# A change to a kernel

A Trainium2 kernel in Tile for eight cores. Each change is traced through the code before it is run; then its result is given, and at the end why.

## The inputs

From the reference program:

~~~python
kernel_name = 'mk_xattn_ffn_d1_seqx_r2_80f759'
_drawn_inputs = setup_float32
def setup_float32(seed: int=0):
    np.random.seed(seed)
    _w = jnp.asarray
    def _rec_inputs():
        import jax
        import jax.numpy as jnp
        _rk = jax.random.key(0)
        x = -0.000125 + 0.9999 * jax.random.normal(jax.random.fold_in(_rk, 1), (8, 100, 512), jnp.float32)
        _lenS = 100 - jax.random.randint(jax.random.fold_in(_rk, 7), (8,), 0, max(1, 100 // 4) + 1, jnp.int32)
        _lenS2 = 722 - jax.random.randint(jax.random.fold_in(_rk, 8), (8,), 0, max(1, 722 // 4) + 1, jnp.int32)
        _ctx_1024P = jax.random.normal(jax.random.fold_in(_rk, 11), (8, 16, 512), jnp.float32)
        _ctx_1024c = jax.random.dirichlet(jax.random.fold_in(_rk, 511), 0.3 * jnp.ones((16,), jnp.float32), (8, 722))
        _ctx_1024t = jnp.einsum('bsk,bkd->bsd', _ctx_1024c, _ctx_1024P)
        _ctx_1024t = _ctx_1024t * jax.lax.rsqrt(jnp.mean(jnp.square(_ctx_1024t)) + 1e-12) * 0.953939
        ctx_1024 = -1.78809e-06 + 0.0312453 * (_ctx_1024t + 0.3 * jax.random.normal(jax.random.fold_in(_rk, 611), (8, 722, 512), jnp.float32))
        return (x, ctx_1024)
    x, ctx_1024 = _rec_inputs()
    def _L0_xattn_setup():
        import jax, jax.numpy as jnp
        import numpy as np
        E, T, H, F = (16, 1024, 512, 2048)
        key = jax.random.key(0)
        kx, k1, k2, k3 = jax.random.split(key, 4)
        s = 1.0 / np.sqrt(H)
        return {'x': jax.random.normal(kx, (E, T, H), dtype=jnp.float32), 'w1': jax.random.normal(k1, (E, F, H), dtype=jnp.float32) * s, 'v1': jax.random.normal(k2, (E, F, H), dtype=jnp.float32) * s, 'w2': jax.random.normal(k3, (E, F, H), dtype=jnp.float32) * s}
    _L0_xattn_all = _L0_xattn_setup()
    _L0_xattn_in = {k: v for k, v in _L0_xattn_all.items() if k in ()}
    del _L0_xattn_all
    def _L0_ffn_setup():
        import jax, jax.numpy as jnp
        import numpy as np
        B, S, D, F, E = (2, 1024, 512, 1024, 16)
        key = jax.random.key(0)
        k = jax.random.split(key, 4)
        scale1 = float(np.sqrt(2.0 / D))
        scale2 = float(np.sqrt(2.0 / F))
        return {'h': jax.random.normal(k[0], (B, S, D), dtype=jnp.float32), 'router_w': jax.random.normal(k[1], (D, E), dtype=jnp.float32) * (1.0 / np.sqrt(D)), 'w1': jax.random.normal(k[2], (E, D, F), dtype=jnp.float32) * scale1, 'b1': jnp.zeros((E, F), dtype=jnp.float32), 'w2': jax.random.normal(k[3], (E, F, D), dtype=jnp.float32) * scale2, 'b2': jnp.zeros((E, D), dtype=jnp.float32)}
    _L0_ffn_all = _L0_ffn_setup()
    _L0_ffn_in = {k: v for k, v in _L0_ffn_all.items() if k in ('router_w', 'w1', 'b1', 'w2', 'b2')}
    del _L0_ffn_all
    return {'x': x, 'ctx_1024': ctx_1024, 'L0_ffn_router_w': _L0_ffn_in['router_w'], 'L0_ffn_w1': _L0_ffn_in['w1'], 'L0_ffn_b1': _L0_ffn_in['b1'], 'L0_ffn_w2': _L0_ffn_in['w2'], 'L0_ffn_b2': _L0_ffn_in['b2']}
def setup_float32(seed=0):
    import zlib
    import numpy as np
    out = dict(_drawn_inputs(seed))
    spreads = {'L0_ffn_b1': (0.0, 0.416), 'L0_ffn_b2': (0.0, 0.407)}
    factors = {}
    for name, (base, spread) in spreads.items():
        noise = np.random.default_rng([zlib.crc32(name.encode()), seed]).standard_normal(out[name].shape)
        drawn = base * np.exp(spread * noise) if base else spread * noise
        out[name] = jnp.asarray(drawn.astype(out[name].dtype))
    for name, factor in factors.items():
        out[name] = (out[name] * factor).astype(out[name].dtype)
    return out
def setup_inputs():
    return {k: jnp.asarray(v).astype(jnp.bfloat16) for k, v in setup_float32(0).items()}
~~~

## The kernel

This version passes the check below.

~~~python
import concourse.bass as bass
from concourse import mybir
from concourse.expressions import smax, smin
from concourse.replica_groups import get_cc_xor_peer_info
BF = mybir.dt.bfloat16
F32 = mybir.dt.float32
U32 = mybir.dt.uint32
I32 = mybir.dt.int32
ACT = mybir.ActivationFunctionType
ALU = mybir.AluOpType
AX = mybir.AxisListType
ET = mybir.EngineType
G = [list(range(8))]
MESH = ("core_a", "core_b", "hbm")
T, D, S, E, F = 100, 512, 722, 16, 1024
NB = 8
CAP = 256
W = CAP - 2
ROUND = 128
MORE = -(-(NB * T - W) // ROUND)
XW = T + E + 1
def input_shard_spec():
    return {
        "x": (MESH, None, None),
        "ctx_1024": (MESH, None, None),
        "L0_ffn_w1": (MESH, None, None),
        "L0_ffn_b1": (MESH, None),
        "L0_ffn_w2": (MESH, None, None),
    }
def kernel(tc, ins, outs):
    nc = tc.nc
    x, ctx = ins["x"], ins["ctx_1024"]
    rw, w1, b1 = ins["L0_ffn_router_w"], ins["L0_ffn_w1"], ins["L0_ffn_b1"]
    w2, b2 = ins["L0_ffn_w2"], ins["L0_ffn_b2"]
    out = outs[0]
    SB = [min(128, S - 128 * j) for j in range(6)]
    PE, AC, DV = ET.PE, ET.Activation, ET.DVE
    with tc.sbuf_pool(name="sb", bufs=1) as pool, tc.psum_pool(name="ps", bufs=1) as psp, \
            tc.manual_schedule(engines={PE, AC, DV, ET.Pool}):
        def sb(shape, dt, name):
            return pool.tile(shape, dt, name=name)
        def ps(shape, dt, name, bank):
            return psp.tile(shape, dt, name=name, tag=f"b{bank}")
        x_sb = sb([T, D], BF, "x_sb")
        nc.sync.dma_start(out=x_sb[:], in_=x[0])
        xw = sb([128, 4, XW], BF, "xw")
        ctx_sb = sb([128, 6, D], BF, "ctx_sb")
        cf = ctx[0]
        nc.vector.memset(xw[:, :, T + E:], 1.0)
        nc.scalar.dma_start(out=ctx_sb[:, 0:2, :], in_=cf[0:256].rearrange("(q p) d -> p q d", p=128))
        nc.sync.dma_start(out=ctx_sb[:, 2:4, :], in_=cf[256:512].rearrange("(q p) d -> p q d", p=128))
        nc.scalar.dma_start(out=ctx_sb[:, 4, :], in_=cf[512:640])
        rw_sb = sb([128, 4, E], BF, "rw_sb")
        nc.sync.dma_start(out=rw_sb[:], in_=rw[:, :].rearrange("(k p) e -> p k e", p=128))
        nc.sync.dma_start(out=ctx_sb[0:82, 5, :], in_=cf[640:722])
        w1_sb = sb([128, 2, 4, F], BF, "w1_sb")
        w2_sb = sb([128, 2, 8, D], BF, "w2_sb")
        b1_r = sb([16, 128], BF, "b1_r")
        b1_sb = sb([1, 2, F], BF, "b1_sb")
        b2_sb = sb([128, D], BF, "b2_sb")
        zero = sb([128, 512], BF, "zero")
        nc.vector.memset(zero[:], 0.0)
        ones = sb([128, CAP], BF, "ones")
        nc.vector.memset(ones[:], 1.0)
        ones32 = sb([T, 128], F32, "ones32")
        nc.vector.memset(ones32[:], 1.0)
        mhalf = sb([T, 1], F32, "mhalf")
        nc.vector.memset(mhalf[:], -0.5)
        qinc = sb([128, 2 * NB + 1], F32, "qinc")
        nc.vector.memset(qinc[:, 0:1], 1.0)
        qs = sb([128, NB], F32, "qs")
        nc.vector.memset(qs[:], 0.0)
        ohT = sb([128, T], BF, "ohT")
        nc.vector.memset(ohT[:], 0.0)
        nc.vector.memset(b2_sb[:], 0.0)
        ctxT = sb([128, 6, 4, 128], BF, "ctxT")
        nc.vector.memset(ctxT[:, 5, :, SB[5]:], 0.0)
        warm_in = sb([128, 1], F32, "warm_in")
        nc.vector.memset(warm_in[:], 0.0)
        dummy = sb([128, 1], F32, "dummy")
        nc.scalar.activation(out=dummy[:], in_=warm_in[:], func=ACT.Gelu_apprx_tanh)
        ident = sb([128, 128], BF, "ident")
        nc.gpsimd.affine_select(out=ident[:], in_=ones[:, :128], pattern=[[-1, 128]], compare_op=ALU.is_equal,
                                fill=0.0, base=0, channel_multiplier=1)
        tri = sb([T, T], BF, "tri")
        nc.gpsimd.affine_select(out=tri[:], in_=ones[:T, :T], pattern=[[1, T]], compare_op=ALU.is_gt,
                                fill=0.0, base=0, channel_multiplier=-1)
        iota_i = sb([128, CAP], I32, "iota_i")
        xall = [sb([128, NB, 256], BF, f"xall{i}") for i in range(2)]
        for i in range(2):
            nc.sync.dma_start(out=xall[i][96:].rearrange("p (a b) f -> p a (b f)", a=4), in_=zero[96:].unsqueeze(1).to_broadcast([32, 4, 512]))
        for e in range(2):
            for i in range(2):
                nc.sync.dma_start(out=w1_sb[:, e, :, i * 512:(i + 1) * 512],
                                  in_=w1[e, :, i * 512:(i + 1) * 512].rearrange("(k p) f -> p k f", p=128))
        nc.sync.dma_start(out=b2_sb[0:E, :], in_=b2[:, :])
        iota0 = sb([T, E], F32, "iota0")
        iotab = sb([128, CAP], BF, "iotab")
        iotac = sb([T, ROUND], BF, "iotac")
        def pool_setup():
            nc.gpsimd.iota(iota_i[:], pattern=[[1, CAP]], base=0, channel_multiplier=0)
            nc.gpsimd.tensor_copy(iota0[:], iota_i[:T, :E])
            nc.gpsimd.tensor_scalar(out=iotab[:], in0=iota_i[:], scalar1=1.0, scalar2=None, op0=ALU.add)
            nc.gpsimd.memset(iotab[:, W:], -1.0)
            nc.gpsimd.tensor_scalar(out=iotac[:], in0=iota_i[:T, :ROUND], scalar1=1.0, scalar2=None, op0=ALU.add)
        pool_setup()
        def ln_stats(srcs, name):
            st = sb([T, len(srcs), 6], F32, name + "_st")
            for i, src in enumerate(srcs):
                nc.vector.bn_stats(out=st[:, i], in_=src)
            mv = sb([T, 2], F32, name + "_mv")
            nc.vector.bn_aggr(out=mv[:], in_=st[:].rearrange("p a b -> p (a b)"))
            ve = sb([T, 1], F32, name + "_ve")
            nc.vector.tensor_scalar(out=ve[:], in0=mv[:, 1:2], scalar1=1e-5, scalar2=None, op0=ALU.add)
            rstd = sb([T, 1], F32, name + "_rstd")
            pw = nc.gpsimd.tensor_tensor(out=rstd[:], in0=ve[:], in1=mhalf[:], op=ALU.pow)
            nm = sb([T, 1], F32, name + "_nm")
            nc.vector.tensor_scalar(out=nm[:], in0=mv[:, 0:1], scalar1=-1.0, scalar2=None, op0=ALU.mult)
            return mv, rstd, nm, pw
        def warm(n, bank, cols=256):
            z = ps([128, cols], F32, "z", bank)
            for _ in range(n):
                nc.tensor.matmul(z[:], lhsT=zero[:, :128], rhs=zero[:, :cols], start=True, stop=True)
        warm(10, 7)
        xT_ps = ps([128, 4, T], BF, "xT_ps", 3)
        for k in range(4):
            nc.tensor.transpose(xT_ps[:, k], x_sb[:, k * 128:(k + 1) * 128], ident[:T, :T])
        nc.scalar.copy(xw[:, :, :T], xT_ps[:])
        mv1, rstd1, nm1, pw1 = ln_stats([x_sb[:]], "l1")
        nc.sync.dma_start(out=b1_r[:], in_=b1[:, :].rearrange("e (c p) -> (e c) p", p=128))
        nc.sync.dma_start(out=b1_sb[:], in_=b1[:, :].rearrange("(o e) f -> o e f", o=1))
        dg = sb([T, 2, T], F32, "dg")
        nc.vector.tensor_scalar(out=dg[:, 0], in0=ident[:T, :T], scalar1=nm1[:], scalar2=None, op0=ALU.mult)
        mc = sb([128, 2 * T], F32, "mc")
        csn = sb([T, E], F32, "csn")
        x1_ps = [ps([128, 2, XW], F32, f"x1_ps{p}", (4, 5, 3)[p]) for p in range(2)]
        t32 = sb([128, 6, T], F32, "t32")
        g32 = sb([128, 6, T], F32, "g32")
        h = sb([128, 6, T], BF, "h")
        c32 = sb([128, 6, E + 1], F32, "c32")
        chl = sb([128, 6, 2, E + 1], BF, "chl")
        def ctx_t(j, copy):
            n = SB[j]
            tp = ps([128, 4, 128], BF, "tp", j % 3)
            for k in range(4):
                nc.tensor.transpose(tp[:, k, :n], ctx_sb[:n, j, k * 128:(k + 1) * 128], ident[:n, :n])
            copy(ctxT[:, j, :, :n], tp[:, :, :n])
        def mm1(j):
            for k in range(4):
                nc.tensor.matmul(x1_ps[j // 2][:, j % 2], lhsT=ctxT[:, j, k], rhs=xw[:, k], start=(k == 0), stop=(k == 3))
        def act1(p, eng):
            xp, s = x1_ps[p], slice(2 * p, 2 * p + 2)
            for i in range(2):
                nc.vector.scalar_tensor_tensor(out=t32[:, 2 * p + i], in0=mc[:, :T], scalar=xp[:, i, T + E:], in1=xp[:, i, :T],
                                               op0=ALU.mult, op1=ALU.add)
            mrb = mc[:, T:2 * T].unsqueeze(1).to_broadcast([128, 2, T])
            nc.vector.tensor_tensor(out=t32[:, s], in0=t32[:, s], in1=mrb, op=ALU.mult)
            nc.scalar.copy(c32[:, s], xp[:, :, T:])
            nc.scalar.copy(chl[:, s, 0], xp[:, :, T:])
            nc.scalar.activation(out=g32[:, s], in_=t32[:, s], func=ACT.Gelu_apprx_tanh)
            nc.gpsimd.tensor_tensor(out=chl[:, s, 1], in0=c32[:, s], in1=chl[:, s, 0], op=ALU.subtract)
            eng.tensor_tensor(out=h[:, s], in0=t32[:, s], in1=g32[:, s], op=ALU.mult)
        def mm2(p):
            for i in range(2):
                j, n = 2 * p + i, SB[2 * p + i]
                for l in range(2):
                    nc.tensor.matmul(lg_ps, lhsT=h[:n, j], rhs=chl[:n, j, l], start=False, stop=(j == 5 and l == 1))
                nc.tensor.matmul(x2_ps, lhsT=h[:n, j], rhs=ctx_sb[:n, j], start=False, stop=(j == 5))
        vcopy, scopy = nc.vector.tensor_copy, nc.scalar.copy
        nc.vector.tensor_scalar(out=dg[:, 1], in0=ident[:T, :T], scalar1=rstd1[:], scalar2=None, op0=ALU.mult)
        ctx_t(0, scopy)
        ctx_t(1, vcopy)
        ctx_t(2, scopy)
        nc.vector.tensor_copy(xw[:, :, T:T + E], rw_sb[:])
        mc_ps = ps([128, 2 * T], F32, "mc_ps", 3)
        nc.tensor.matmul(mc_ps[:], lhsT=ones32[:], rhs=dg[:], start=True, stop=True)
        nc.vector.tensor_copy(mc[:], mc_ps[:])
        mm1(0)
        mm1(1)
        ctx_t(3, scopy)
        ctx_t(4, scopy)
        mm1(2)
        ctx_t(5, scopy)
        act1(0, nc.gpsimd)
        mm1(3)
        act1(1, nc.gpsimd)
        cs_ps = ps([T, E], F32, "cs_ps", 6)
        for k in range(4):
            nc.tensor.matmul(cs_ps[:], lhsT=ones[:, :T], rhs=xw[:, k, T:T + E], start=(k == 0), stop=(k == 3))
        x2_ps = ps([T, D], F32, "x2_ps", 0)[:]
        nc.tensor.matmul(x2_ps, lhsT=ident[:T, :T], rhs=x_sb[:], start=True, stop=False)
        x1_ps.append(ps([128, 2, XW], F32, "x1_ps2", 3))
        mm1(4)
        mm1(5)
        lg_ps = ps([T, E + 1], F32, "lg_ps", 4)[:]
        for k in range(4):
            nc.tensor.matmul(lg_ps, lhsT=xw[:, k, :T], rhs=xw[:, k, T:], start=(k == 0), stop=False)
        act1(2, nc.vector)
        nc.scalar.activation(out=dummy[:], in_=warm_in[:], func=ACT.Gelu)
        nc.vector.tensor_scalar(out=csn[:], in0=cs_ps[:], scalar1=-1.0 / D, scalar2=None, op0=ALU.mult)
        mm2(0)
        mm2(1)
        mm2(2)
        oall = sb([T, NB, 2], BF, "oall")
        with tc.collective(replica_groups=G, shared_outs=[oall[:], xall[0][:T], xall[1][:T]], sems=5, stream="o") as cc:
            nm2 = sb([T, 1], F32, "nm2")
            nc.vector.tensor_scalar(out=nm2[:], in0=lg_ps[:, E:], scalar1=-1.0 / D, scalar2=None, op0=ALU.mult)
            lg = sb([T, E], F32, "lg")
            nc.vector.scalar_tensor_tensor(out=lg[:], in0=csn[:], scalar=lg_ps[:, E:], in1=lg_ps[:, :E], op0=ALU.mult, op1=ALU.add)
            sq = sb([T, D], BF, "sq")
            ss = sb([T, 1], F32, "ss")
            nc.scalar.activation(out=sq[:], in_=x2_ps, func=ACT.Square, bias=nm2[:], accum_out=ss[:])
            mx = sb([T, 8], F32, "mx")
            nc.vector.max(mx[:], lg[:])
            mi = sb([T, 8], U32, "mi")
            nc.vector.max_index(mi[:], mx[:], lg[:])
            mif = sb([T, 1], F32, "mif")
            nc.vector.tensor_copy(mif[:], mi[:, 0:1])
            oh = sb([T, E], BF, "oh")
            nc.vector.tensor_scalar(out=oh[:], in0=iota0[:], scalar1=mif[:], scalar2=None, op0=ALU.is_equal)
            var2 = sb([T, 1], F32, "var2")
            nc.gpsimd.tensor_scalar(out=var2[:], in0=ss[:], scalar1=1.0 / D, scalar2=1e-5, op0=ALU.mult, op1=ALU.add)
            rstd2 = sb([T, 1], F32, "rstd2")
            nc.gpsimd.tensor_tensor(out=rstd2[:], in0=var2[:], in1=mhalf[:], op=ALU.pow)
            xn2 = [sb([T, 128], BF, f"xn2{k}") for k in range(4)]
            shift = sb([T, 1], F32, "shift")
            for k in range(2):
                nc.vector.tensor_scalar(out=xn2[k][:], in0=x2_ps[:, k * 128:(k + 1) * 128], scalar1=nm2[:], scalar2=rstd2[:],
                                        op0=ALU.add, op1=ALU.mult)
                if k == 0:
                    nc.vector.tensor_tensor(out=shift[:], in0=nm2[:], in1=rstd2[:], op=ALU.mult)
            for k in range(2, 4):
                nc.scalar.activation(out=xn2[k][:], in_=x2_ps[:, k * 128:(k + 1) * 128], func=ACT.Identity, scale=rstd2[:], bias=shift[:])
            incs = [cc.remote_dma_broadcast_einops(oall[:], oh[:].rearrange("p (s e) -> p s e", s=8), remote_sem=cc.sems[0],
                                                   rearrange="R p S e -> S p R e")]
            xk = [xall[k // 2][:T, :, (k % 2) * 128:(k % 2 + 1) * 128] for k in range(4)]
            for k in range(4):
                incs.append(cc.remote_dma_broadcast_einops(xk[k], xn2[k][:], remote_sem=cc.sems[1 + k], repeat="R p f -> S p R f"))
            for sem, inc, dst in zip(cc.sems, incs, [oall[:]] + xk):
                cc.wait_inc(sem, inc, acquire=[dst])
        part = [sb([128, NB, T], BF, f"part{i}") for i in range(4)]
        yr = [sb([128, NB, T], BF, f"yr{i}") for i in range(4)]
        fall = [sb([T, NB, 256], BF, f"fall{i}") for i in range(2)]
        fin = [sb([T, 256], BF, f"fin{i}") for i in range(2)]
        with tc.collective(replica_groups=G, shared_outs=[t[:] for t in yr + fall], sems=6, stream="r") as cc:
            z = sb([T, 1], F32, "z")
            nc.vector.tensor_scalar(out=z[:], in0=mx[:, 0:1], scalar1=rstd2[:], scalar2=0.5, op0=ALU.mult, op1=ALU.mult)
            th = sb([T, 1], F32, "th")
            gated = nc.scalar.activation(out=th[:], in_=z[:], func=ACT.Tanh)
            def after_tokens(dma):
                tc.add_manual_dep(dma.ins, gated.ins.name,
                                  mybir.DependencyInfo(mybir.DependencyClass.Sync, mybir.DependencyReason.DATA),
                                  reason="the tokens leave first")
            for i in range(2):
                for e in range(2):
                    after_tokens(nc.sync.dma_start(out=w2_sb[:, e, :, i * 256:(i + 1) * 256],
                                                   in_=w2[e, :, i * 256:(i + 1) * 256].rearrange("(k p) f -> p k f", p=128)))
            ovf = sb([128, 4, NB * T], BF, "ovf")
            after_tokens(nc.sync.dma_start(out=ovf[:].rearrange("p c (h t) -> p (c h) t", h=2),
                                           in_=zero[:, :4 * T].unsqueeze(1).to_broadcast([128, 8, 4 * T])))
            b1T = sb([128, 16], F32, "b1T")
            bt_ps = ps([128, 16 + T], BF, "bt_ps", 5)
            nc.tensor.transpose(bt_ps[:, :16], b1_r[:], ident[:16, :16])
            nc.tensor.transpose(bt_ps[:E, 16:], oh[:], ident[:T, :T])
            nc.scalar.copy(b1T[:], bt_ps[:, :16])
            nc.scalar.copy(ohT[:E], bt_ps[:E, 16:])
            x2 = sb([T, D], F32, "x2")
            nc.scalar.copy(x2[:], x2_ps)
            gps = [ps([128, 2 * CAP], F32, f"gp{k}", (2, 3, 4, 7)[k]) for k in range(4)]
            def clear(k):
                nc.tensor.matmul(gps[k][:], lhsT=zero[:, :128], rhs=zero[:], start=True, stop=True)
            for k in range(4):
                clear(k)
            oflat = oall[:].rearrange("p b e -> p e b")
            pc_ps = ps([128, 2, 2 * NB], F32, "pc_ps", 1)
            nc.tensor.matmul(pc_ps[:, 1], lhsT=ones[:T, :128], rhs=oflat, start=True, stop=True)
            nc.tensor.matmul(pc_ps[:T, 0], lhsT=tri[:], rhs=oflat, start=True, stop=True)
            bb_ps = ps([T, D], F32, "bb_ps", 5)
            nc.tensor.matmul(bb_ps[:], lhsT=ohT[:], rhs=b2_sb[:], start=True, stop=True)
            nc.vector.tensor_tensor_scan(out=qinc[:, 1:], data0=ones[:, :2 * NB], data1=pc_ps[:, 1], initial=1.0,
                                         op0=ALU.mult, op1=ALU.add)
            ci = sb([1, 6], I32, "ci")
            nc.gpsimd.tensor_scalar(out=ci[:, 0:2], in0=qinc[0:1, NB::NB], scalar1=-1.0, scalar2=1.0, op0=ALU.add, op1=ALU.max)
            nc.gpsimd.tensor_scalar(out=ci[:, 2:3], in0=qinc[0:1, NB:NB + 1], scalar1=-1.0, scalar2=float(W), op0=ALU.add, op1=ALU.min)
            cl = sb([1, 2], F32, "cl")
            nc.gpsimd.tensor_scalar(out=cl[:], in0=qinc[0:1, NB::NB], scalar1=-1.0, scalar2=float(W), op0=ALU.add, op1=ALU.min)
            nc.gpsimd.tensor_scalar(out=ci[:, 3:4], in0=qinc[0:1, 2 * NB:], scalar1=ROUND / 2 - 1.5 - W, scalar2=1.0 / ROUND,
                                    op0=ALU.add, op1=ALU.mult)
            nc.gpsimd.tensor_scalar(out=ci[:, 4:5], in0=cl[:, 0:1], scalar1=1.0, scalar2=None, op0=ALU.max)
            nc.gpsimd.tensor_tensor(out=cl[:, 1:2], in0=cl[:, 1:2], in1=cl[:, 0:1], op=ALU.subtract)
            nc.gpsimd.tensor_scalar(out=ci[:, 5:6], in0=cl[:, 1:2], scalar1=1.0, scalar2=None, op0=ALU.max)
            q = sb([T, 2 * NB], F32, "q")
            nc.vector.tensor_tensor(out=q[:], in0=pc_ps[:T, 0], in1=qinc[:T, :2 * NB], op=ALU.add)
            nc.vector.tensor_tensor(out=q[:].rearrange("p (e b) -> p e b", e=2), in0=q[:].rearrange("p (e b) -> p e b", e=2), in1=oflat, op=ALU.mult)
            nc.vector.tensor_tensor(out=qs[:T], in0=q[:, :NB], in1=q[:, NB:], op=ALU.add)
            P = sb([128, NB, CAP], BF, "P")
            for b in (NB - 1,):
                dist = sb([128, CAP], BF, f"dist{b}")
                nc.scalar.activation(out=dist[:], in_=iotab[:], func=ACT.Abs, scale=-1.0, bias=qs[:, b:b + 1])
                nc.scalar.activation(out=P[:, b], in_=dist[:], func=ACT.Relu, scale=-1.0, bias=1.0)
            for b in range(NB - 1):
                nc.vector.tensor_scalar(out=P[:, b], in0=iotab[:], scalar1=qs[:, b:b + 1], scalar2=None, op0=ALU.is_equal)
            def load(c, engines, hi, lo=0):
                return nc.values_load(ci[0:1, c:c + 1], engines=engines, min_val=lo, max_val=hi,
                                      skip_runtime_bounds_check_because="bounded where it is made")
            asr = [nc.scalar.shape_register(i) for i in range(2)]
            def act_shapes(a, b):
                nc.scalar.move_shape(asr, [[(1, a)], [(1, b)]])
            off = load(2, [DV], CAP)
            gate = sb([T, 1], F32, "gate")
            nc.vector.tensor_scalar(out=gate[:], in0=th[:], scalar1=0.5, scalar2=0.5, op0=ALU.mult, op1=ALU.add)
            res = sb([T, D], F32, "res")
            nc.vector.scalar_tensor_tensor(out=res[:], in0=bb_ps[:], scalar=gate[:], in1=x2[:], op0=ALU.mult, op1=ALU.add)
            PT = sb([128, 2, NB, T], BF, "PT")
            def slots_to_tokens(m):
                pt = ps([128, NB, T], BF, "pt", m)
                for b in range(NB):
                    nc.tensor.transpose(pt[:, b], P[:T, b, m * 128:(m + 1) * 128], ident[:T, :T])
                nc.vector.tensor_copy(PT[:, m], pt[:])
            xs = [sb([128, 4, CAP], BF, f"xs{e}") for e in range(2)]
            warm(2, 6, 512)
            sr = [nc.tensor.shape_register(i) for i in range(4)]
            def pe_shapes(a, b, o):
                nc.tensor.move_shape([sr[0], sr[1], sr[3]], [[(1, a)], [(1, b)], [(1, o)]])
            nAB = load(1, [PE, AC, DV], NB * T, 1)
            nc.tensor.move_shape([sr[2]], [[(1, smin(nAB, CAP))]])
            def gather(k, b):
                nc.tensor.matmul(gps[k][:, :CAP].shape_from_register(sr[2]), lhsT=xall[k // 2][:, b, (k % 2) * 128:(k % 2 + 1) * 128],
                                 rhs=P[:, b].shape_from_register(sr[2]), start=(b == 0), stop=(b == NB - 1))
            for b in range(NB):
                gather(0, b)
                gather(1, b)
            for k in (2, 3):
                for b in range(NB):
                    gather(k, b)
            nA = load(0, [PE, AC], NB * T, 1)
            nB = smax(nAB - nA, 1)
            pe_shapes(nA, nB, 1)
            act_shapes(nA, nB)
            P_o = sb([T, NB, ROUND], BF, "P_o")
            q_o = sb([T, NB], F32, "q_o")
            mask = sb([128, 2], F32, "mask")
            xr_o = sb([128, D], BF, "xr_o")
            x_o = sb([128, 4, ROUND], BF, "x_o")
            hr_o = sb([128, 2, F], BF, "hr_o")
            h_o = sb([128, 16, ROUND], BF, "h_o")
            y_o = sb([128, D], BF, "y_o")
            PT_o = sb([128, NB, T], BF, "PT_o")
            sem_o = tc.alloc_semaphore("further")
            def further(rounds, banks):
                V, M, A = nc.vector, nc.tensor, nc.scalar
                phases = []
                def phase(engine, *steps):
                    phases.append((engine, steps))
                def rows_of_tokens():
                    for i in range(2):
                        for b in range(NB):
                            last = M.matmul(banks[0][:, i * 256:(i + 1) * 256], lhsT=P_o[:, b], rhs=xall[i][:T, b],
                                            start=(b == 0), stop=(b == NB - 1))
                    return last
                def expert_of_slot():
                    for b in range(NB):
                        last = M.matmul(banks[1][:, 0:2], lhsT=P_o[:, b], rhs=oall[:, b], start=(b == 0), stop=(b == NB - 1))
                    return last
                def turned(bank, srcs, n, w):
                    for i, src in enumerate(srcs):
                        last = M.matmul(banks[bank][:, i * w:(i + 1) * w], lhsT=src, rhs=ident[:n, :n], start=True, stop=True)
                    return last
                def up(e, i):
                    M.matmul(banks[2 * e + i][:], lhsT=ones[0:1, :ROUND], rhs=b1_sb[:, e, i * 512:(i + 1) * 512], start=True, stop=False)
                    for k in range(4):
                        last = M.matmul(banks[2 * e + i][:], lhsT=x_o[:, k], rhs=w1_sb[:, e, k, i * 512:(i + 1) * 512],
                                        start=False, stop=(k == 3))
                    return last
                def down():
                    for i in range(16):
                        last = M.matmul(banks[0][:], lhsT=h_o[:, i], rhs=w2_sb[:, i // 8, i % 8], start=(i == 0), stop=(i == 15))
                    return last
                def back(c, g):
                    return M.matmul(banks[2 * (c % 2) + g][:, :4 * T], lhsT=y_o[:, c * 128:(c + 1) * 128],
                                    rhs=PT_o[:, 4 * g:4 * g + 4], start=True, stop=True)
                def add(c, g):
                    o = ovf[:, c, 4 * T * g:4 * T * (g + 1)]
                    return V.tensor_tensor(out=o, in0=o, in1=banks[2 * (c % 2) + g][:, :4 * T], op=ALU.add)
                ei = [(e, i) for e in range(2) for i in range(2)]
                phase(V, *[lambda b=b: V.tensor_scalar(out=P_o[:, b], in0=iotac[:], scalar1=q_o[:, b:b + 1], scalar2=None,
                                                       op0=ALU.is_equal) for b in range(NB)])
                phase(M, rows_of_tokens, expert_of_slot,
                      *[lambda g=g: turned(2 + g, [P_o[:, 4 * g + b] for b in range(4)], T, T) for g in range(2)])
                phase(V, lambda: V.tensor_copy(xr_o[:], banks[0][:]), lambda: V.tensor_copy(mask[:], banks[1][:, 0:2]),
                      *[lambda g=g: V.tensor_copy(PT_o[:, 4 * g:4 * g + 4].rearrange("p b t -> p (b t)"), banks[2 + g][:, :4 * T])
                        for g in range(2)])
                phase(M, lambda: turned(0, [xr_o[:, k * 128:(k + 1) * 128] for k in range(4)], 128, 128))
                phase(V, lambda: V.tensor_copy(x_o[:].rearrange("p k n -> p (k n)"), banks[0][:]))
                phase(M, *[lambda e=e, i=i: up(e, i) for e, i in ei])
                phase(A, *[lambda e=e, i=i: A.activation(out=hr_o[:, e, i * 512:(i + 1) * 512], in_=banks[2 * e + i][:],
                                                         func=ACT.Gelu, scale=mask[:, e:e + 1]) for e, i in ei])
                phase(M, *[lambda e=e, i=i: turned(2 * e + i, [hr_o[:, e, i * 512 + c * 128:i * 512 + (c + 1) * 128] for c in range(4)],
                                                   128, 128) for e, i in ei])
                phase(A, *[lambda e=e, i=i: A.copy(h_o[:, 8 * e + 4 * i:8 * e + 4 * i + 4].rearrange("p c n -> p (c n)"),
                                                   banks[2 * e + i][:]) for e, i in ei])
                phase(M, down)
                phase(A, lambda: A.copy(y_o[:], banks[0][:]))
                for half in range(2):
                    cg = [(2 * half + c, g) for c in range(2) for g in range(2)]
                    phase(M, *[lambda c=c, g=g: back(c, g) for c, g in cg])
                    phase(V, *[lambda c=c, g=g: add(c, g) for c, g in cg])
                phase(V, lambda: V.tensor_scalar(out=q_o[:], in0=q_o[:], scalar1=-float(ROUND), scalar2=None, op0=ALU.add))
                total = sum(len(steps) for _, steps in phases)
                with nc.Fori(0, rounds, engines=[PE, AC, DV]) as i:
                    count = 0
                    for engine, steps in phases:
                        engine.wait_ge(sem_o, i * total + count)
                        for step in steps:
                            step().then_inc(sem_o, 1)
                        count += len(steps)
            with tc.If(nAB > W):
                cA, cB = load(4, [PE, AC], W, 1), load(5, [PE, AC], W, 1)
                pe_shapes(cA, cB, 5 * T)
                act_shapes(cA, cB)
                rounds = load(3, [PE, AC, DV], MORE, 1)
                nc.vector.tensor_scalar(out=q_o[:], in0=qs[:T], scalar1=-float(W), scalar2=None, op0=ALU.add)
                banks = [ps([128, 2 * CAP], F32, "bank_o", k) for k in (5, 6, 0, 1)]
                with tc.tile_critical(name="further", sync_engine=DV):
                    further(rounds, banks)
            for k in range(4):
                gp = gps[k]
                nc.scalar.activation(out=xs[0][:, k].shape_from_register(asr[0]), in_=gp[:, :CAP].shape_from_register(asr[0]), func=ACT.Copy)
                nc.vector.tensor_copy(xs[1][:, k], gp[:, bass.ds(off, CAP)])
            slots_to_tokens(0)
            hT = [sb([128, 8, CAP], BF, f"hT{e}") for e in range(2)]
            order = [(c + 1 - e, e) for c in range(-1, 8) for e in range(2) if 0 <= c + 1 - e < 8]
            for n, (c, e) in enumerate(order):
                if n == 11:
                    slots_to_tokens(1)
                i = n % 6
                hp = gps[i][:, :CAP] if i < 4 else ps([128, CAP], F32, "hp", i + 1)[:]
                for k in range(4):
                    nc.tensor.matmul(hp.shape_from_register(sr[e]), lhsT=w1_sb[:, e, k, c * 128:(c + 1) * 128],
                                     rhs=xs[e][:, k].shape_from_register(sr[e]), start=(k == 0), stop=(k == 3))
                nc.scalar.activation(out=hT[e][:, c].shape_from_register(asr[e]), in_=hp.shape_from_register(asr[e]),
                                     func=ACT.Gelu, bias=b1T[:, 8 * e + c:8 * e + c + 1])
            ysb = sb([128, 2, 4, 128], BF, "ysb")
            yT = sb([128, 4, 2 * CAP], BF, "yT")
            def stage2(c):
                ya = ps([128, CAP], F32, "ya", (5, 6)[c % 2])
                yb = gps[c]
                for e, y in enumerate((ya, yb)):
                    yd = y[:, :CAP].shape_from_register(sr[e])
                    for k in range(8):
                        nc.tensor.matmul(yd, lhsT=w2_sb[:, e, k, c * 128:(c + 1) * 128],
                                         rhs=hT[e][:, k].shape_from_register(sr[e]), start=(k == 0), stop=(k == 7))
                nc.scalar.activation(out=yT[:, c, :CAP].shape_from_register(asr[0]), in_=ya[:].shape_from_register(asr[0]), func=ACT.Copy)
                nc.vector.tensor_copy(yT[:, c, bass.ds(off, CAP)], yb[:, :CAP])
            def y_rows(c):
                tp = ps([128, 2, 128], BF, "typ", c % 2)
                for m in range(2):
                    nc.tensor.transpose(tp[:, m], yT[:, c, m * 128:(m + 1) * 128], ident[:])
                scopy(ysb[:, :, c], tp[:])
            def ungather(c):
                for g, (b0, bz) in enumerate(((0, 5), (5, NB))):
                    up = ps([128, bz - b0, T], F32, "up", ((2, 3), (4, 5), (6, 2), (3, 4))[c][g])
                    for m in range(2):
                        nc.tensor.matmul(up[:], lhsT=ysb[:, m, c], rhs=PT[:, m, b0:bz], start=(m == 0), stop=(m == 1 and g == 1))
                    o = ovf[:, c, b0 * T:bz * T]
                    if g:
                        nc.vector.tensor_tensor(out=part[c][:, b0:], in0=up[:], in1=o.rearrange("p (b t) -> p b t", t=T), op=ALU.add)
                    else:
                        nc.tensor.matmul(up[:].rearrange("p b t -> p (b t)").shape_from_register(sr[3]), lhsT=ident[:],
                                         rhs=o.shape_from_register(sr[3]), start=False, stop=True)
                        scopy(part[c][:, :bz], up[:])
            stage2(0)
            stage2(1)
            y_rows(0)
            stage2(2)
            y_rows(1)
            ungather(0)
            stage2(3)
            y_rows(2)
            ungather(1)
            y_rows(3)
            ungather(2)
            ungather(3)
            def to_rank0(H):
                sem = cc.sems[4 + H]
                scopy(fall[H][:, 0], fin[H][:])
                for arm in tc.SwitchCoreId([ET.Pool, ET.SP], n=128):
                    r = arm.logical % 8
                    peers = [get_cc_xor_peer_info(arm.logical - r + q, q, node_id_4=arm.node_id_4) for q in range(8)]
                    if r == 0:
                        cc.wait_inc(sem, sum(bin(p.peer_dma_mask).count("1") for p in peers[1:]), acquire=[fall[H][:]])
                        nc.sync.dma_start(out=out[:, :, H * 256:(H + 1) * 256].rearrange("b t d -> t b d"), in_=fall[H][:])
                    else:
                        p = peers[r]
                        cc.remote_dma(fall[H][:, r], fin[H][:], remote_sem=sem, pid=p.peer_pid,
                                      routing_id=p.peer_routing_id, dma_engine_mask=p.peer_dma_mask)
            for c in range(4):
                inc = cc.remote_dma_broadcast_einops(yr[c][:], part[c][:], remote_sem=cc.sems[c], rearrange="R p S f -> S p R f")
                cc.wait_inc(cc.sems[c], inc, acquire=[yr[c][:]])
            for p, bank in (((0, 1), 7), ((2,), 0), ((3,), 1)):
                sm = ps([T, len(p), 128], F32, "sm", bank)
                for j, c in enumerate(p):
                    for b in range(NB):
                        nc.tensor.matmul(sm[:, j], lhsT=yr[c][:, b], rhs=ident[:], start=(b == 0), stop=(b == NB - 1))
                lo, hi, H = p[0] * 128, (p[-1] + 1) * 128, p[0] // 2
                nc.vector.scalar_tensor_tensor(out=fin[H][:, lo - 256 * H:hi - 256 * H], in0=sm[:].rearrange("t c d -> t (c d)"),
                                               scalar=gate[:], in1=res[:, lo:hi], op0=ALU.mult, op1=ALU.add)
                if p[-1] % 2:
                    to_rank0(H)
~~~

## The check

Each version is built for the chip and then run in the instruction-level simulator with its race detector on. The run must end, and the outputs must be finite and agree with the reference within bounds. A version can fail by a data race, a semaphore race, a deadlock, NaN or inf, wrong values, a read of memory that it has not written, or a refusal by the build. The simulator fills memory that was never written with NaN and refuses most reads of bytes that still belong to an earlier tile. Tile gives a tile its slot at its first write; tiles of one tag take their slots in the order in which the code first writes them, while other ready work may be reordered; a deadlock over slots is found when the kernel is built.

## Change 1, to the kernel above

~~~diff
--- before.py
+++ after.py
@@ -263,9 +263,6 @@
             nc.tensor.transpose(bt_ps[:, :16], b1_r[:], ident[:16, :16])
             nc.tensor.transpose(bt_ps[:E, 16:], oh[:], ident[:T, :T])
             nc.scalar.copy(b1T[:], bt_ps[:, :16])
-            nc.scalar.copy(ohT[:E], bt_ps[:E, 16:])
-            x2 = sb([T, D], F32, "x2")
-            nc.scalar.copy(x2[:], x2_ps)
             gps = [ps([128, 2 * CAP], F32, f"gp{k}", (2, 3, 4, 7)[k]) for k in range(4)]
             def clear(k):
                 nc.tensor.matmul(gps[k][:], lhsT=zero[:, :128], rhs=zero[:], start=True, stop=True)
@@ -275,13 +272,12 @@
             pc_ps = ps([128, 2, 2 * NB], F32, "pc_ps", 1)
             nc.tensor.matmul(pc_ps[:, 1], lhsT=ones[:T, :128], rhs=oflat, start=True, stop=True)
             nc.tensor.matmul(pc_ps[:T, 0], lhsT=tri[:], rhs=oflat, start=True, stop=True)
-            bb_ps = ps([T, D], F32, "bb_ps", 5)
-            nc.tensor.matmul(bb_ps[:], lhsT=ohT[:], rhs=b2_sb[:], start=True, stop=True)
+            warm(3, 6, 512)
             nc.vector.tensor_tensor_scan(out=qinc[:, 1:], data0=ones[:, :2 * NB], data1=pc_ps[:, 1], initial=1.0,
                                          op0=ALU.mult, op1=ALU.add)
             ci = sb([1, 6], I32, "ci")
-            nc.gpsimd.tensor_scalar(out=ci[:, 0:2], in0=qinc[0:1, NB::NB], scalar1=-1.0, scalar2=1.0, op0=ALU.add, op1=ALU.max)
-            nc.gpsimd.tensor_scalar(out=ci[:, 2:3], in0=qinc[0:1, NB:NB + 1], scalar1=-1.0, scalar2=float(W), op0=ALU.add, op1=ALU.min)
+            nc.vector.tensor_scalar(out=ci[:, 0:2], in0=qinc[0:1, NB::NB], scalar1=-1.0, scalar2=1.0, op0=ALU.add, op1=ALU.max)
+            nc.vector.tensor_scalar(out=ci[:, 2:3], in0=qinc[0:1, NB:NB + 1], scalar1=-1.0, scalar2=float(W), op0=ALU.add, op1=ALU.min)
             cl = sb([1, 2], F32, "cl")
             nc.gpsimd.tensor_scalar(out=cl[:], in0=qinc[0:1, NB::NB], scalar1=-1.0, scalar2=float(W), op0=ALU.add, op1=ALU.min)
             nc.gpsimd.tensor_scalar(out=ci[:, 3:4], in0=qinc[0:1, 2 * NB:], scalar1=ROUND / 2 - 1.5 - W, scalar2=1.0 / ROUND,
@@ -300,6 +296,9 @@
                 nc.scalar.activation(out=P[:, b], in_=dist[:], func=ACT.Relu, scale=-1.0, bias=1.0)
             for b in range(NB - 1):
                 nc.vector.tensor_scalar(out=P[:, b], in0=iotab[:], scalar1=qs[:, b:b + 1], scalar2=None, op0=ALU.is_equal)
+            nc.scalar.copy(ohT[:E], bt_ps[:E, 16:])
+            x2 = sb([T, D], F32, "x2")
+            nc.scalar.copy(x2[:], x2_ps)
             def load(c, engines, hi, lo=0):
                 return nc.values_load(ci[0:1, c:c + 1], engines=engines, min_val=lo, max_val=hi,
                                       skip_runtime_bounds_check_because="bounded where it is made")
@@ -307,10 +306,6 @@
             def act_shapes(a, b):
                 nc.scalar.move_shape(asr, [[(1, a)], [(1, b)]])
             off = load(2, [DV], CAP)
-            gate = sb([T, 1], F32, "gate")
-            nc.vector.tensor_scalar(out=gate[:], in0=th[:], scalar1=0.5, scalar2=0.5, op0=ALU.mult, op1=ALU.add)
-            res = sb([T, D], F32, "res")
-            nc.vector.scalar_tensor_tensor(out=res[:], in0=bb_ps[:], scalar=gate[:], in1=x2[:], op0=ALU.mult, op1=ALU.add)
             PT = sb([128, 2, NB, T], BF, "PT")
             def slots_to_tokens(m):
                 pt = ps([128, NB, T], BF, "pt", m)
@@ -318,7 +313,6 @@
                     nc.tensor.transpose(pt[:, b], P[:T, b, m * 128:(m + 1) * 128], ident[:T, :T])
                 nc.vector.tensor_copy(PT[:, m], pt[:])
             xs = [sb([128, 4, CAP], BF, f"xs{e}") for e in range(2)]
-            warm(2, 6, 512)
             sr = [nc.tensor.shape_register(i) for i in range(4)]
             def pe_shapes(a, b, o):
                 nc.tensor.move_shape([sr[0], sr[1], sr[3]], [[(1, a)], [(1, b)], [(1, o)]])
@@ -429,8 +423,18 @@
                 nc.vector.tensor_copy(xs[1][:, k], gp[:, bass.ds(off, CAP)])
             slots_to_tokens(0)
             hT = [sb([128, 8, CAP], BF, f"hT{e}") for e in range(2)]
+            def residual():
+                bb_ps = ps([T, D], F32, "bb_ps", 0)
+                nc.tensor.matmul(bb_ps[:], lhsT=ohT[:], rhs=b2_sb[:], start=True, stop=True)
+                gate = sb([T, 1], F32, "gate")
+                nc.vector.tensor_scalar(out=gate[:], in0=th[:], scalar1=0.5, scalar2=0.5, op0=ALU.mult, op1=ALU.add)
+                res = sb([T, D], F32, "res")
+                nc.vector.scalar_tensor_tensor(out=res[:], in0=bb_ps[:], scalar=gate[:], in1=x2[:], op0=ALU.mult, op1=ALU.add)
+                return res, gate
             order = [(c + 1 - e, e) for c in range(-1, 8) for e in range(2) if 0 <= c + 1 - e < 8]
             for n, (c, e) in enumerate(order):
+                if n == 8:
+                    res, gate = residual()
                 if n == 11:
                     slots_to_tokens(1)
                 i = n % 6
~~~

### Trace

1. The hunks, in order.
 - Hunk 1 removes the ScalarE copies into `ohT[:E]` and `x2` from their place after `b1T`. Their sources are `bt_ps` (tag b5) and `x2_ps` (tag b0).
 - Hunk 2 removes `bb_ps` (b5) and its matmul and adds `warm(3, 6, 512)` (a tile `z`, tag b6). It moves `ci[:, 0:2]` and `ci[:, 2:3]` from Pool to VectorE.
 - Hunk 3 puts the two copies after the writes of `P`.
 - Hunk 4 removes `gate` and `res` from before the gathers.
 - Hunk 5 removes `warm(2, 6, 512)`.
 - Hunk 6 adds `residual()`, with `bb_ps` now on tag b0, called at `n == 8`.

2. Does the late copy of `ohT` still find its bytes in bank 5? The two transposes write `bt_ps[:, :16]` and `bt_ps[:E, 16:]`. ScalarE reads the first part at once and the second after `P[:, 7]`. With the old `bb_ps` gone, the next tile of tag b5 is `bank_o` with k=5 inside `tc.If(nAB > W)`, then `hp` at n=4 (i=4, bank 5). Both are first written after the `ohT` copy in code order, so they depend on the release that includes it. No other tile enters bank 5 in between.

3. The same for `x2_ps` in bank 0. Its readers are `sq`, the four `xn2` pieces and, last, `nc.scalar.copy(x2[:], x2_ps)`. The next b0 tiles are `bank_o` with k=0, then `pt` of `slots_to_tokens(0)`. Both come after the moved copy. Nothing writes bank 0 while the tile waits: the clears use 2, 3, 4, 7, `pc_ps` uses 1, and the warming uses 6. The values survive.

4. Can the delayed copies close a cycle? ScalarE now runs b1T, `dist`, `P[:, 7]`, `ohT`, `x2`. `dist` waits for `qs`, made by VectorE from `q`, which needs `pc_ps` from TensorE. TensorE reaches `pc_ps` after the bt transposes and the clears of `gps`. Those clears need the older tiles of banks 2, 3, 4 and 7 released. For bank 4 that is `lg_ps`, read by `nm2` and `lg` on VectorE; for bank 3 it is `x1_ps2`, read in `act1(2, ...)`. None of these readers is the moved `ohT` or `x2` copy. The chain runs one way, and the edges from `x2` to later TensorE work, the one through `bank_o`/`pt` among them, come after the gathers.

5. The warming in bank 6: `ps([128, 512], F32, ...)` is 2048 bytes, one whole bank, with operands `zero[:, :128]` and `zero[:, :512]`, both memset. The previous b6 tile is `cs_ps`, whose one reader is the `csn` tensor_scalar on VectorE, issued before `mm2(0)`. The next b6 tiles are `bank_o` with k=6 and `hp` at n=5. Each matmul has start=True and nobody reads the result. The wait on `csn` is long met.

6. `ci` on VectorE. `qinc` has 17 columns, so `NB::NB` takes columns 8 and 16, two values for `ci[:, 0:2]`; `NB:NB + 1` is one value for `ci[:, 2:3]`. Inputs are fp32 in SBUF and the output is int32 in SBUF, all on partition 0. The scan starts at 1.0, so column 8 is 1 + nA and column 16 is 1 + nAB; minus 1 gives integers no larger than 800. The Trainium skill says VectorE computes in fp32 and is exact below 2^24, so the conversion has nothing to round. Pool still writes `ci[:, 3:4]`, `[:, 4:5]` and `[:, 5:6]`, which are other bytes.

7. Could a load see `ci` early, now that VectorE both writes column 2 and loads `off`? The Trainium skill warns that a same-engine read after write is not safe by issue order and needs a semaphore. Tile tracks the access to `ci[0:1, 2:3]` and generates the waits, counting engines and their sequencers as separate processors, so the register load gets its edge. Column 1 is loaded by PE, AC and DV under the same tracking. The internals of `values_load` are not printed.

8. The scan and the `ci` writes add VectorE instructions before `q`. Does either have two SBUF inputs in different quadrants? The scan reads `ones` in SBUF and `pc_ps` in PSUM; the `ci` instructions have one tensor input each. All start at partition 0.

9. Names: `gate` and `res` are now bound by `res, gate = residual()` at n == 8. `order` has 16 entries (c from -1 to 7, two per trip, filtered): c=-1 gives (0,0)→e=0 has index 0 and e=1 has -1, rejected; c=7 gives only (7,1). So n runs 0..15 and 8 is reached once. The first uses are in the last loop over `p`, after that. Nothing between, including `further`, uses either name.

10. `residual()` in bank 0. The previous b0 tile is `pt` from `slots_to_tokens(0)`, written by eight transposes and read by `tensor_copy(PT[:, 0], pt[:])`, issued before the loop. `bb_ps` waits for that copy. VectorE's queue up to it holds `xs[1]` copies, which need the gathers; these are ahead of it on TensorE. At n=8, i=2, so `hp` is gps[2] (bank 3); bank 0 holds no open group, and start=True clears only its own bank.

11. Are the operands written? `ohT` is memset whole and rows :16 are filled by the moved copy; `b2_sb` is memset whole and rows 0:16 come by DMA. `th` is ScalarE's Tanh, `x2` is the moved copy; both precede the loop. `res` takes one PSUM input, `bb_ps`, plus SBUF `x2` and pointer scalar `gate`, which is legal.

12. What follows on bank 0: `y_rows(0)` opens `typ` on b0 and so waits for `res`. VectorE reaches `res` after `gate`, needing only `bb_ps`. At n=11 `pt` is on bank 1 and `PT[:, 1]` is copied after `res`. The `yT` copies of `stage2` come later in VectorE's queue. TensorE never waits on a VectorE instruction that sits behind one needing later TensorE work.

13. The bank 0 typ tile, `ungather` and later sums (banks 7, 0, 1) are unchanged, and `sm` on b0 comes after `typ`. SBUF use does not grow: the same tiles exist, only created later. The values of `res` and `gate` are unchanged, since `x2_ps`, `oh` and `b2_sb` do not change between the old and new places.

14. Weighing: no fault was found. The riskiest new access is `bb_ps` on bank 0 between `pt` and `typ`, closed by the copy `nc.vector.tensor_copy(PT[:, m], pt[:])` before it and the `res` read before `y_rows(0)`. What remains is the load of `off` from a column VectorE itself writes. The forecast is that the version will pass.

Verdict before the run: it passes the check (chance of passing: 90 in 100).

### Result

The version passed the check.

## Why change 1 passed

A near version deadlocked:

~~~text
concourse.bass_interp.DeadlockException: Deadlock detected!
Tile bank_o_539 (needed by I-516, BassTileConditionalBlock from kernel.py::413) is waiting for a slot of tag 'b5' of pool 'ps' (bufs=1); all of that tag's slots are held by bb_ps_487.
If the tiles on a line above must be live at the same time, raise bufs= for their tag or give some of them another tag.
Core 0, ins I-741, InstActivation from kernel.py::424 deadlocked waiting for instruction I-532, InstMoveShape from kernel.py::307 to start in instruction I-741
Core 0, ins I-741, InstActivation from kernel.py::424 deadlocked waiting for instruction I-516, BassTileConditionalBlock from kernel.py::413 to start in instruction I-741
[cut]
~~~

From that version to this one:

~~~diff
--- before.py
+++ after.py
@@ -328,6 +328,4 @@
                 for b in range(NB):
                     gather(k, b)
-            bb_ps = ps([T, D], F32, "bb_ps", 5)
-            nc.tensor.matmul(bb_ps[:], lhsT=ohT[:], rhs=b2_sb[:], start=True, stop=True)
             nA = load(0, [PE, AC], NB * T, 1)
             nB = smax(nAB - nA, 1)
@@ -425,11 +423,17 @@
                 nc.vector.tensor_copy(xs[1][:, k], gp[:, bass.ds(off, CAP)])
             slots_to_tokens(0)
-            gate = sb([T, 1], F32, "gate")
-            nc.vector.tensor_scalar(out=gate[:], in0=th[:], scalar1=0.5, scalar2=0.5, op0=ALU.mult, op1=ALU.add)
-            res = sb([T, D], F32, "res")
-            nc.vector.scalar_tensor_tensor(out=res[:], in0=bb_ps[:], scalar=gate[:], in1=x2[:], op0=ALU.mult, op1=ALU.add)
             hT = [sb([128, 8, CAP], BF, f"hT{e}") for e in range(2)]
+            def residual():
+                bb_ps = ps([T, D], F32, "bb_ps", 0)
+                nc.tensor.matmul(bb_ps[:], lhsT=ohT[:], rhs=b2_sb[:], start=True, stop=True)
+                gate = sb([T, 1], F32, "gate")
+                nc.vector.tensor_scalar(out=gate[:], in0=th[:], scalar1=0.5, scalar2=0.5, op0=ALU.mult, op1=ALU.add)
+                res = sb([T, D], F32, "res")
+                nc.vector.scalar_tensor_tensor(out=res[:], in0=bb_ps[:], scalar=gate[:], in1=x2[:], op0=ALU.mult, op1=ALU.add)
+                return res, gate
             order = [(c + 1 - e, e) for c in range(-1, 8) for e in range(2) if 0 <= c + 1 - e < 8]
             for n, (c, e) in enumerate(order):
+                if n == 8:
+                    res, gate = residual()
                 if n == 11:
                     slots_to_tokens(1)
~~~

The easiest place to break was the PSUM slot of `bb_ps`. In the near version it sat on tag b5, first written just after the gathers. Its only reader, the `res` instruction, stood after `slots_to_tokens(0)`, beyond `with tc.If(nAB > W)`. Inside that block `bank_o` takes tags b5, b6, b0 and b1 with bufs=1.

The message names this: `bank_o_539`, needed by the BassTileConditionalBlock I-516, waits for b5, held by `bb_ps_487`. The block is scheduled as one unit, so it cannot start until `res` has read `bb_ps`. `res` comes behind work after the block: likely VectorE's order put it behind the `xs[1]` copies, themselves after the If. The printed lines also show I-741, a ScalarE activation, waiting for I-516.

In this version `ps([T, D], F32, "bb_ps", 0)` is made inside `residual()`, called at `n == 8`. Write and read both follow the If, so no tile of b5 or b0 straddles it on that account. On b0 the earlier `pt` is released by `nc.vector.tensor_copy(PT[:, m], pt[:])`, and the later `typ` follows `res`. `bt_ps` and `x2_ps`, which do hold b5 and b0 longer, are read by the two moved ScalarE copies, still before the If.

On a chip. No chip run of this version is shown, and a pass in the simulator leaves that open.

The trace in hindsight. Steps 2, 3 and 10 decided it: the moved copies read b5 and b0 before `bank_o`, and `bb_ps` lives wholly after the block between `pt` and `typ`. Step 12 closed the later waits.

Step 8 is false in one clause: "The scan reads `ones` in SBUF and `pc_ps` in PSUM; the `ci` instructions have one tensor input each" holds, but "add VectorE instructions" counts the scan, which both versions have; only two `ci` writes are added. Step 10 misnames a bank: `gps[2]` takes the third entry of `(2, 3, 4, 7)`, so it is in bank 4, not bank 3; neither is bank 0, so its conclusion stands.

The pass settles, for the simulator, step 7's doubt about the load of `off`. The trace did not say that the If is scheduled as one unit, which is why a straddling tile of a tag that `bank_o` takes would deadlock; the `gps` tiles straddle the block too, but on b2, b3, b4 and b7, which it does not take.

To carry over. When a PSUM tile's write or read moves around a Tile conditional block that takes slots of the same tag with bufs=1, check that its last reader is issued before the block, or its first write after it.
